# A change to a kernel

A Trainium2 kernel in raw Bass. Each change is traced through the code before it is run; then its result is given, and at the end why.

## The inputs

The reference program's inputs, by name, type and shape:

~~~text
L0_attn_x: float32 [2, 2048, 256]
L0_attn_norm_w: float32 [256]
L0_attn_in_proj_w: float32 [1024, 256]
L0_attn_conv_w: float32 [512, 4]
L0_attn_conv_b: float32 [512]
L0_attn_x_proj_w: float32 [48, 512]
L0_attn_dt_proj_w: float32 [512, 16]
L0_attn_dt_proj_b: float32 [512]
L0_attn_A_log: float32 [512, 16]
L0_attn_D: float32 [512]
L0_attn_out_proj_w: float32 [256, 512]
L0_ffn_w1_w: float32 [1024, 256]
L0_ffn_w1_s: float32 [1024]
L0_ffn_w2_w: float32 [1024, 256]
L0_ffn_w2_s: float32 [1024]
L0_ffn_h1_w: float32 [1024, 1024]
L0_ffn_h1_s: float32 [1024]
L0_ffn_h2_w: float32 [1024, 1024]
L0_ffn_h2_s: float32 [1024]
L0_ffn_w3_w: float32 [256, 1024]
L0_ffn_w3_s: float32 [256]
~~~

## The kernel

This version passes the check below. Parts that the changes do not touch are left out, as marked.

~~~python
from contextlib import ExitStack
import concourse.bass as bass
from concourse import mybir
ALU = mybir.AluOpType
ACT = mybir.ActivationFunctionType
AX = mybir.AxisListType
F32 = mybir.dt.float32
F32R = mybir.dt.float32r
I32 = mybir.dt.int32
P = 128
T = 256
TT = T // P
LN_EPS = 1e-5
RMS_EPS = 1.1920928955078125e-07
LN_EXP = "natural_log_exp_and_others"
class Steps:
    def __init__(self, sem, names):
        self.sem, self.names = sem, list(names)
        self.per_chunk = len(self.names)
    def at(self, chunk, name):
        return chunk * self.per_chunk + (2 * self.per_chunk + self.names.index(name) + 1)
    def piece(self, chunk, index):
        return chunk * (16 * self.per_chunk) + index * 16 + (2 * self.per_chunk + 1) * 16
def build(nc, x, in_proj, x_proj, dt_proj, out_proj, w1, w2, h1, h2, w3, cols, w3_s, out):
    B, L, DM = x.shape
    R, DI = dt_proj.shape
    N = (x_proj.shape[1] - R) // 2
    HID = w1.shape[1]
    CONV = 4
    DT, KM, HM = DI // P, DM // P, HID // P
    CHUNKS = B * L // T
    PER_SEQ = L // T
    assert B == 2 and PER_SEQ % 2 == 0 and N % 2 == 0 and (DT, KM, HM, TT) == (4, 2, 8, 2) and DM == T
    at, col_at = 0, {}
# ... lines 35 to 39 left out
    x_in = x.rearrange("b (c t p) d -> (b c) p t d", t=TT, p=P)
    x_out = out.rearrange("b (c t p) d -> (b c) p t d", t=TT, p=P)
    ctx = ExitStack()
    with ctx:
# ... lines 44 to 47 left out
        def sem(name):
            return ctx.enter_context(nc.semaphore(name))
# ... lines 50 to 62 left out
        A = sb("A", [P, DT * N])
        ident = sb("ident", [P, P])
        ones = sb("ones", [P, 1])
        xh = sb("xh", [P, TT, DM])
# ... lines 67 to 74 left out
        hn = e_sp[:, 0:2, :]
        hT = e_sp[:, 2:4, :]
        dtx = xdbl[AT_DT:AT_DT + R, :]
        all_stats = sb("stats", [P, 3, TT, 6])
        hstat, tstat, fstat = (all_stats[:, i, :, :] for i in range(3))
        moments = sb("moments", [P, 3, TT, 2])
        hmv, tmv, fmv = (moments[:, i, :, :] for i in range(3))
        hsm = sb("hsm", [P, 12, TT])
        LOADS, PER_LOAD = 8, N // 8
# ... lines 84 to 88 left out
        CONSTS = (-1.0, -0.5, 1.5, LN_EPS, RMS_EPS)
        consts = sb("consts", [P, len(CONSTS), TT])
        minus_one, minus_half, three_halves, ln_eps, rms_eps = (consts[:, i, :] for i in range(len(CONSTS)))
        carry = sb("carry", [P, N, DT])
        first_decay = sb("first_decay", [P, N, DT])
# ... lines 94 to 105 left out
        mr = [sb(f"mr{i}", [P, 2, TT]) for i in range(2)]
# ... lines 107 to 119 left out
        hP = [pb(f"hP{i}", [P, 2, T]) for i in range(2)]
        fP = [pb(f"fP{i}", [P, 2, T]) for i in range(2)]
# ... lines 122 to 129 stand in the diff
        acc_vec = Steps(sem("acc_vec"), [f"y{t}_{n}" for n in range(N) for t in range(TT)])
        tail_vec = Steps(sem("tail_vec"),
# ... lines 132 to 139 stand in the diff
        tail_act = Steps(sem("tail_act"),
                         ["o_base", "o_norm", "xf", "xf_hi"] + [f"a{m}" for m in range(HM)]
                         + ["silu1", "silu0", "hi0_1", "hi0_0"] + [f"h1_{m}" for m in range(HM - 1)]
                         + ["gelu1_0", f"h1_{HM - 1}", "hi1_0", "gelu1_1", "hi1_1"])
        end_act = Steps(sem("end_act"), [f"h2_{m}" for m in range(HM - 1)]
                        + ["gelu2_0", f"h2_{HM - 1}", "hi2_0", "gelu2_1", "hi2_1", "w3", "norm"])
        head_pe = Steps(sem("head_pe"), ["hT", "z0", "z1", "u0", "u1", "xp", "cT", "d0", "d1"])
        turn_pe = Steps(sem("turn_pe"), [f"t{t}_{n}" for n in range(N) for t in range(TT)])
        tail_pe = Steps(sem("tail_pe"),
                        ["yT0", "yT1", "out", "xfT"] + [f"a{i}" for i in range(HM // 2)] + [f"b{i}" for i in B_ORDER]
                        + [f"h1_{m}" for m in range(HM)])
# ... lines 151 to 157 stand in the diff
        scan_pool = Steps(sem("scan_pool"), [f"{k}{n}" for n in range(N) for k in ("product", "dBu")])
        tail_pool = Steps(sem("tail_pool"), ["x1", "lo0_1", "lo0_0"])
        end_pool = Steps(sem("end_pool"), ["lo1_0", "lo1_1", "lo2_0", "lo2_1", "out", "sum"])
        xh_in = Steps(sem("xh_in"), ["dma"] * 15 + ["landed"])
        xt_in = Steps(sem("xt_in"), ["dma"] * 15 + ["landed"])
        b_stored = Steps(sem("b_stored"), ["dma"] * 15 + ["landed"])
        b_in = [Steps(sem(f"b_in{i}"), range(LOADS // 2)) for i in range(2)]
        out_stored = Steps(sem("out_stored"), ["dma"] * 15 + ["landed"])
        tail_piece_in = Steps(sem("tail_piece_in"), range(TAIL_PIECES))
        tail_piece_used = Steps(sem("tail_piece_used"), range(TAIL_PIECES))
        end_piece_in = Steps(sem("end_piece_in"), range(END_PIECES))
        end_piece_used = Steps(sem("end_piece_used"), range(END_PIECES))
# ... lines 170 to 186 left out
        def start(eng, *steps):
            for s in steps:
                eng.sem_inc(s.sem, 2 * s.per_chunk)
        def iterate(engine, body):
            body(-1, 1, head=True, prepare=True)
            body(0, 0, scan=True, head=True)
            body(1, 1, scan=True, head=True, tail=True)
            with engine.Fori(0, CHUNKS // 2 - 2) as j:
                body(j * 2 + 2, 0, scan=True, head=True, tail=True, end=True,
                     seq_start=(j * 2 == PER_SEQ - 2), j=j)
                body(j * 2 + 3, 1, scan=True, head=True, tail=True, end=True,
                     head_seq_start=(j * 2 == PER_SEQ - 4))
            body(CHUNKS - 2, 0, scan=True, head=True, tail=True, end=True)
            body(CHUNKS - 1, 1, scan=True, tail=True, end=True)
# ... lines 201 to 206 stand in the diff
            return [s for s in range(len(STAGES))
                    if (c, hs) == ((-1, (20, 22, 27, 29)[s]) if s < 4 else (0, 1 + (s - 4) * 8 // 5))]
# ... lines 209 to 219 left out
        def ring(par, use):
            return fP[(par + USES.index(use)) % 2]
        def last_reader(c, use, tail=True, end=True):
# ... lines 223 to 246 left out
        def _(sp):
# ... lines 248 to 261 left out
            def load_stage(s):
                w, src, k = STAGES[s]
                if s >= 3:
                    sp.wait_ge(stage_counted, s - 2)
                rows = src.rearrange("(k p) n -> p k n", p=P)
                n = SC // src.shape[1]
                sp.dma_start(staging[s % 3].rearrange("p (k n) -> p k n", k=n), rows[:, k:k + n, :])\
                  .then_inc(stage_in[s % 3], 16)
            for s in range(3):
                load_stage(s)
            some_lo = [None]
            def tiles_of(layer):
                return layer.rearrange("(q k p) (m n) -> m q p k n", k=2, p=P, n=P)
            pairs = HM // 2
# ... lines 276 to 281 stand in the diff
                if end:
                    with sp.If(some_lo[0] != 0):
                        with sp.Fori(0, HM) as m:
                            for q in range(pairs):
                                sp.wait_ge(tail_piece_used.sem, tail_piece_used.at(c - 2, TAIL_PIECES - 1))
                                sp.wait_ge(end_piece_used.sem, end_piece_used.at(c - 2, 0) - 1 + q + m * pairs)
                                sp.dma_start(piece, tiles_of(h2)[m, q]).then_inc(end_piece_in.sem, 16)
# ... lines 289 to 296 left out
                if tail:
                    with sp.If(some_lo[0] != 0):
# ... lines 299 to 302 left out
                        for half in (1, 0):
                            with sp.Fori(0, HM // 2) as m:
                                sp.wait_ge(tail_piece_used.sem,
                                           tail_piece_used.at(c - 1, HM + (1 - half) * HM // 2) - 1 + m)
                                sp.dma_start(piece, tiles_of(w2)[half * HM // 2 + m, 0]).then_inc(tail_piece_in.sem, 16)
# ... lines 308 to 312 left out
                    with sp.Else():
                        sp.nop()
# ... lines 315 to 323 stand in the diff
                if prepare:
                    for s in range(3, len(STAGES)):
                        load_stage(s)
            iterate(sp, body)
# ... lines 328 to 334 stand in the diff
                pool.memset(consts[:, i, :], v).then_inc(carry_clear, 1)
            pool.wait_ge(carry_clear, 2 + len(CONSTS))
# ... lines 337 to 342 left out
            def root(steps, c, names, w, g, s, r):
                w_, h_, g_, s_, sw_, n_, r_ = names
                pool.wait_ge(steps.sem, steps.at(c, w_))
                pool.tensor_tensor(r, w, minus_half, ALU.mult).then_inc(steps.sem, 1)
                pool.tensor_tensor(g, w, minus_half, ALU.pow).then_inc(steps.sem, 1)
                pool.wait_ge(steps.sem, steps.at(c, g_))
                pool.tensor_tensor(s, g, g, ALU.mult).then_inc(steps.sem, 1)
                pool.wait_ge(steps.sem, steps.at(c, s_))
                pool.tensor_tensor(s, s, r, ALU.mult).then_inc(steps.sem, 1)
                pool.wait_ge(steps.sem, steps.at(c, sw_))
                pool.tensor_tensor(s, s, three_halves, ALU.add).then_inc(steps.sem, 1)
                pool.wait_ge(steps.sem, steps.at(c, n_))
                pool.tensor_tensor(r, s, g, ALU.mult).then_inc(steps.sem, 1)
                pool.wait_ge(steps.sem, steps.at(c, r_))
            def normal(steps, c, mark, mv, sm, row):
                w, g, s, m = (sm[:, i, :] for i in range(row + 2, row + 6))
                names = [mark + k for k in ROOT]
                pool.tensor_tensor(m, mv[:, :, 0], minus_one, ALU.mult).then_inc(steps.sem, 1)
                pool.tensor_tensor(w, mv[:, :, 1], ln_eps, ALU.add).then_inc(steps.sem, 1)
                root(steps, c, names[1:8], w, g, s, sm[:, row, :])
                pool.tensor_tensor(sm[:, row + 1, :], m, sm[:, row, :], ALU.mult).then_inc(steps.sem, 1)
# ... lines 364 to 378 left out
            def carry_in(c, half, first):
                rows = slice(half * N // 2, (half + 1) * N // 2)
                def clear():
                    pool.wait_ge(head_act.sem, head_act.at(c, "first_decay"))
# ... lines 383 to 386 left out
                def decayed():
                    pool.wait_ge(head_act.sem, head_act.at(c, "first_decay"))
                    pool.wait_ge(carry_act.sem, carry_act.at(c - 1, f"h{(half + 1) * N // 2 - 1}"))
                    pool.wait_ge(scan_pool.sem, scan_pool.at(c - 1, f"dBu{(half + 1) * N // 2 - 1}"))
                    pool.tensor_tensor(carried[:, rows, :], carry[:, rows, :], first_decay[:, rows, :],
                                       ALU.mult).then_inc(carry_pool.sem, 1)
                if isinstance(first, bool):
# ... lines 394 to 397 left out
                else:
                    with pool.If(first):
                        clear()
# ... lines 401 to 426 stand in the diff
                    pool.wait_ge(A_made, 2)
                    pool.tensor_tensor(first_decay[:, :, :], A[:, :].rearrange("p (d n) -> p n d", n=N),
                                       delta[hp][:, None, :, 0].broadcast_to([P, N, DT]),
# ... lines 430 to 436 stand in the diff
                pool.wait_ge(act_steps.sem, act_steps.at(c, name))
                return pool.tensor_tensor(Glo[:, rows, :], Rw[:, rows, :], Ghi[:, rows, :].bitcast(F32), ALU.subtract)
            def tail_step(f, fp, hs):
                if hs in (5, 8):
                    s, row = ("o", 0) if hs == 5 else ("x", 6)
                    pool.wait_ge(tail_vec.sem, tail_vec.at(f, f"{s}_aggr"))
                    normal(tail_ln, f, f"{s}_", tmv, tsm, row)
                if hs == 7:
                    pool.wait_ge(tail_act.sem, tail_act.at(f, "o_norm"))
                    pool.wait_ge(out_stored.sem, out_stored.at(f - 2, "landed"))
                    pool.tensor_tensor(x1[fp][:, :, :], xt[:, :, :], o[:, :, :], ALU.add).then_inc(tail_pool.sem, 1)
                if hs == 20:
                    low_part(tail_act, f, "hi0_1", 1).then_inc(tail_pool.sem, 1)
                if hs == 22:
                    low_part(tail_act, f, "hi0_0", 0).then_inc(tail_pool.sem, 1)
            def end_step(g, gp, hs):
# ... lines 453 to 456 left out
                if hs == 16:
                    pool.wait_ge(end_act.sem, end_act.at(g, "w3"))
                    pool.wait_ge(late_in, 16 * LATE)
                    pool.tensor_tensor(o[:, :, :], o[:, :, :], s_3[:, None, :].broadcast_to([P, TT, DM]),
                                       ALU.mult).then_inc(end_pool.sem, 1)
                if hs == 18:
                    pool.wait_ge(end_vec.sem, end_vec.at(g, "aggr"))
                    normal(end_ln, g, "", fmv, fsm, 0)
                if hs == 20:
                    pool.wait_ge(end_act.sem, end_act.at(g, "norm"))
                    pool.tensor_tensor(x1[gp][:, :, :], x1[gp][:, :, :], o[:, :, :], ALU.add).then_inc(end_pool.sem, 1)
            def body(c, par, scan=False, head=False, tail=False, end=False, prepare=False,
                     seq_start=None, head_seq_start=None, j=None):
                for hs in range(HALVES):
                    n = hs // 2
                    if scan and hs == 9:
# ... lines 473 to 490 stand in the diff
            start(pe, head_pe, turn_pe, tail_pe, end_pe, tail_piece_used, end_piece_used)
            pe.wait_ge(ident_made, 3)
# ... lines 493 to 498 left out
            def split_products(dst, w, cols_, hi, lo, ks, used, landed, chunk, piece, second=None):
# ... lines 500 to 520 left out
            def turn(c, par, n, t):
                if t == 0:
                    pe.wait_ge(scan_vec.sem, scan_vec.at(c, f"d23_{n}"))
                if n > 0:
                    pe.wait_ge(acc_vec.sem, acc_vec.at(c, f"y{t}_{n - 1}"))
                else:
                    pe.wait_ge(acc_vec.sem, acc_vec.at(c - 1, f"y{t}_{N - 1}"))
                for d in range(DT):
                    mm = pe.transpose(sT[t][:, d * P:(d + 1) * P], S[slot(par, n)][:, d, t * P:(t + 1) * P],
# ... lines 530 to 547 stand in the diff
                        m = (2 * q + d + DT) % (2 * DT)
                        mm = products(hP[(q + 1) % 2][:, d, :], lambda k: w_in[:, k, m * P:(m + 1) * P],
                                      lambda k: hT[:, k, :], KM)
                    mm.then_inc(head_pe.sem, 1)
                if hs == 20:
                    pe.wait_ge(head_act.sem, head_act.at(h, "silu1"))
                    products(hP[1][0:XC, 0, :], lambda k: w_x[:, k, :], lambda k: uc[hp][:, k, :],
                             DT).then_inc(head_pe.sem, 1)
                if hs == 22:
                    pe.wait_ge(head_act.sem, head_act.at(h, "dtx"))
# ... lines 558 to 560 left out
                    mm.then_inc(head_pe.sem, 1)
# ... lines 562 to 623 left out
            def tail_step(f, fp, hs):
# ... lines 625 to 679 left out
            def body(c, par, scan=False, head=False, tail=False, end=False, prepare=False,
                     seq_start=None, head_seq_start=None, j=None):
                for hs in range(HALVES):
# ... lines 683 to 703 left out
                    if isinstance(c, int) and c == 1 and hs == 0:
                        pe.wait_ge(flag_set, 2)
                        some_lo[0] = pe.value_load(some_inexact[0:1, 0:1], min_val=0, max_val=1)
# ... lines 707 to 713 stand in the diff
            act.preload_act_table_set(LN_EXP)
            act.activation(A[:, :], c_("A_log", 0, DT * N), ACT.Exp).then_inc(A_made, 1)
# ... lines 716 to 718 left out
            def round_stage(s):
                w, src, k = STAGES[s]
                n = SC // src.shape[1]
                act.wait_ge(stage_in[s % 3], 16 * (s // 3 + 1))
# ... lines 723 to 728 stand in the diff
                    act.wait_ge(scan_vec.sem, scan_vec.at(c, f"{read}{n - 1}"))
                else:
                    act.wait_ge(scan_vec.sem, scan_vec.at(c - 1, f"{read}{N - 1}"))
                for i in range(2):
                    d = 2 * half + i
                    a = act.activation(dA[half][:, i, 1:], delta[par][:, d, 1:], ACT.Exp,
                                       scale=A[:, d * N + n:d * N + n + 1])
                a.then_inc(decay_act.sem, 1)
            def keep(c, par, n):
                act.wait_ge(scan_vec.sem, scan_vec.at(c, f"d23_{n}"))
                act.copy(carry[:, n, :], S[slot(par, n)][:, :, T - 1]).then_inc(carry_act.sem, 1)
            def store_B(h, hp):
                act.wait_ge(head_act.sem, head_act.at(h, "dtx"))
# ... lines 742 to 746 left out
                    act.wait_ge(b_stored.sem, b_stored.at(h, "landed"))
# ... lines 748 to 755 left out
            def normed(dst, src, sm, r):
                for t in range(TT):
                    a = act.activation(dst[:, t, :], src[:, t, :], ACT.Identity,
                                       scale=sm[:, r, t:t + 1], bias=sm[:, r + 1, t:t + 1])
                return a
            def halo(h, first):
                ahead, last = u_ext[:, :, 0:CONV - 1], u_ext[:, :, T:T + CONV - 1]
                def clear():
                    act.wait_ge(carry_clear, 2)
                    act.wait_ge(head_vec.sem, head_vec.at(h - 1, "tap2"))
                    act.copy(ahead, zeros[:, :, None].broadcast_to([P, DT, CONV - 1])).then_inc(head_act.sem, 1)
                def shift():
                    act.wait_ge(head_vec.sem, head_vec.at(h - 1, "tap2"))
                    act.copy(ahead, last).then_inc(head_act.sem, 1)
                if isinstance(first, bool):
# ... lines 771 to 774 left out
                else:
                    with act.If(first):
# ... lines 777 to 804 stand in the diff
                        a = act.activation(u, u, ACT.Identity,
                                           scale=c_("conv_w", d * CONV + CONV - 1), bias=c_("conv_b", d))
                    a.then_inc(head_act.sem, 1)
                if hs == 21:
                    act.wait_ge(head_pe.sem, head_pe.at(h, "xp"))
                    act.wait_ge(head_pe.sem, head_pe.at(h - 1, "cT"))
                    act.wait_ge(b_stored.sem, b_stored.at(h - 1, "landed"))
                    act.copy(xdbl[:, :], hP[1][0:XC, 0, :]).then_inc(head_act.sem, 1)
                if hs == 22:
                    store_B(h, hp)
                if hs == 22:
                    act.wait_ge(head_pe.sem, head_pe.at(h, "cT"))
                    act.wait_ge(acc_vec.sem, acc_vec.at(h - 2, f"y{TT - 1}_{N - 1}"))
                    act.copy(CT[hp][:, :, :], hP[1][:, 1, 0:TT * XC].rearrange("p (t n) -> p t n", t=TT)[:, :, AT_C:XC])\
                       .then_inc(head_act.sem, 1)
                if hs in (23, 24):
                    q = hs - 23
                    act.wait_ge(head_pe.sem, head_pe.at(h, f"d{q}"))
                    for i in range(2):
                        d = 2 * q + i
                        act.activation(delta[hp][:, d, :], hP[q][:, i, :], ACT.Relu, bias=c_("dt_b", d))
                        a = act.activation(hP[q][:, i, :], hP[q][:, i, :], ACT.Abs, bias=c_("dt_b", d))
                    a.then_inc(head_act.sem, 1)
                if hs == 24:
                    act.wait_ge(head_act.sem, head_act.at(h, "v1"))
                    for q in range(2):
                        a = act.activation(hP[q][:, :, :], hP[q][:, :, :], ACT.Exp, scale=-1.0)
# ... lines 832 to 840 stand in the diff
                        a = act.activation(hP[q][:, :, :], hP[q][:, :, :], ACT.Ln, bias=1.0)
                    a.then_inc(head_act.sem, 1)
            def silus(h, hp, f, fp, head, tail):
                if tail:
                    act.wait_ge(tail_act.sem, tail_act.at(f, f"a{HM - 1}"))
                    for i in (1, 0):
                        half = slice(i * HM // 2, (i + 1) * HM // 2)
                        act.activation(Rw[:, half, :], Rw[:, half, :], ACT.Silu).then_inc(tail_act.sem, 1)
                if head:
                    act.wait_ge(head_vec.sem, head_vec.at(h, "tap2"))
                    for q in range(2):
                        act.activation(uc[hp][:, 2 * q:2 * q + 2, :], hP[(q + 1) % 2][:, :, :],
                                       ACT.Silu).then_inc(head_act.sem, 1)
                    act.wait_ge(head_act.sem, head_act.at(h, "z1"))
                    act.activation(z[hp][:, :, :], z[hp][:, :, :], ACT.Silu).then_inc(head_act.sem, 1)
                act.preload_act_table_set(LN_EXP)
            def tail_step(f, fp, hs):
# ... lines 858 to 863 stand in the diff
                    normed(o, o, tsm, 0).then_inc(tail_act.sem, 1)
                if hs == 10:
                    act.wait_ge(tail_ln.sem, tail_ln.at(f, "x_nmr"))
                    normed(o, x1[fp], tsm, 6).then_inc(tail_act.sem, 1)
                if hs == 14:
                    act.wait_ge(tail_pe.sem, tail_pe.at(f, "xfT"))
                    act.copy(xfT_hi, ring(1 - fp, "xfT")[:, :, :]).then_inc(tail_act.sem, 1)
                if hs in (16, 17):
                    if hs == 16:
                        act.wait_ge(end_pool.sem, end_pool.at(f - 1, "lo2_1"))
                    for i in (2 * hs - 32, 2 * hs - 31):
                        act.wait_ge(tail_pe.sem, tail_pe.at(f, f"a{i}"))
                        for t in range(2):
                            m = 2 * i + t
                            act.activation(Rw[:, m, :], ring(1 - fp, f"a{i}")[:, t, :], ACT.Copy,
                                           scale=c_("w1_s", m)).then_inc(tail_act.sem, 1)
                if hs in (20, 22):
                    half = 1 if hs == 20 else 0
                    rows = slice(half * HM // 2, (half + 1) * HM // 2)
                    if hs == 20:
                        act.wait_ge(end_pe.sem, end_pe.at(f - 1, "w3"))
                    act.wait_ge(tail_vec.sem, tail_vec.at(f, f"b{(half + 1) * HM // 2 - 1}"))
                    act.copy(Ghi[:, rows, :], Rw[:, rows, :]).then_inc(tail_act.sem, 1)
                if 25 <= hs < 32:
                    m = hs - 25
# ... lines 889 to 894 stand in the diff
            def gelu(c, steps, done, half):
                rows = slice(half * HM // 2, (half + 1) * HM // 2)
                act.wait_ge(steps.sem, steps.at(c, done))
                act.activation(Rw[:, rows, :], Rw[:, rows, :], ACT.Gelu).then_inc(steps.sem, 1)
            def round_half(c, steps, done, half):
                rows = slice(half * HM // 2, (half + 1) * HM // 2)
                act.wait_ge(steps.sem, steps.at(c, done))
# ... lines 902 to 914 stand in the diff
                if 4 <= hs < 12:
                    m = hs - 4
                    if m == 0:
                        act.wait_ge(end_pool.sem, end_pool.at(g, "lo1_1"))
                    if m == HM - 1:
                        gelu(g, end_act, f"h2_{HM // 2 - 1}", 0)
                    scaled(g, end_act, end_pe, f"h2_{m}", m, ring(gp, f"h2_{m}"), c_("h2_s", m))
                if hs == 11:
                    round_half(g, end_act, "gelu2_0", 0)
                    gelu(g, end_act, f"h2_{HM - 1}", 1)
# ... lines 925 to 929 left out
                    act.wait_ge(end_ln.sem, end_ln.at(g, "nmr"))
                    normed(o, o, fsm, 0).then_inc(end_act.sem, 1)
            def body(c, par, scan=False, head=False, tail=False, end=False, prepare=False,
                     seq_start=None, head_seq_start=None, j=None):
                for hs in range(HALVES):
# ... lines 935 to 943 left out
                    if head and hs >= HALVES - 2:
                        front(c + 1, 1 - par, 0, hs % 2)
                    if end:
                        end_step(c - 2, par, hs)
                    if tail:
# ... lines 949 to 962 stand in the diff
            def mark_stage(s):
                w, src, k = STAGES[s]
# ... lines 965 to 968 left out
            def stats(steps, c, names, src, stat, mv):
                for t in range(TT):
                    a = dve.bn_stats(stat[:, t, :], src[:, t, :])
                a.then_inc(steps.sem, 1)
                dve.wait_ge(steps.sem, steps.at(c, names[0]))
                dve.memset(gate[:, :], 0.0)
                for t in range(TT):
                    a = dve.bn_aggr(mv[:, t, :], stat[:, t, :])
                a.then_inc(steps.sem, 1)
            def back(c, par, n, half):
# ... lines 979 to 981 left out
                dve.wait_ge(decay_act.sem, decay_act.at(c, f"{('e01_', 'e23_')[half]}{n}"))
                pair = s[:, 2 * half:2 * half + 2, :].rearrange("p d t -> p (d t)")
                a = dve.tensor_tensor_scan(pair, dA[half][:, :, :].rearrange("p d t -> p (d t)"), pair, 0.0,
                                           ALU.mult, ALU.add)
                a.then_inc(scan_vec.sem, 1)
            def gather(c, par, n, t):
                dve.wait_ge(turn_pe.sem, turn_pe.at(c, f"t{t}_{n}"))
                y, w = acc[:, t, :], CT[par][:, t, n:n + 1]
                if n == 0:
                    dve.wait_ge(head_act.sem, head_act.at(c, "ct"))
                    dve.wait_ge(tail_pe.sem, tail_pe.at(c - 1, "yT1"))
                    a = dve.tensor_scalar(y, sT[t][:, :], w, None, ALU.mult)
                else:
# ... lines 995 to 1006 stand in the diff
                        dve.wait_ge(head_vec.sem, head_vec.at(h, f"tap{k - 1}"))
                    for d in range(DT):
                        u = hP[(d // 2 + 1) % 2][:, d % 2, :]
                        a = dve.scalar_tensor_tensor(u, u_ext[:, d, k:k + T], c_("conv_w", d * CONV + k), u,
                                                     ALU.mult, ALU.add)
                    a.then_inc(head_vec.sem, 1)
                if hs == 25:
                    dve.wait_ge(head_act.sem, head_act.at(h, "e"))
                    for q in range(2):
                        a = dve.tensor_scalar(X[hp][:, 2 * q:2 * q + 2, :], hP[q][:, :, :], 1.0, -1.0, ALU.add, ALU.add)
                    a.then_inc(head_vec.sem, 1)
                    dve.wait_ge(head_vec.sem, head_vec.at(h, "t1"))
# ... lines 1019 to 1036 left out
            def tail_step(f, fp, hs, head):
                if hs == 2:
                    for i in range(2):
                        dve.wait_ge(tail_pe.sem, tail_pe.at(f, f"yT{i}"))
                        for d in (2 * i, 2 * i + 1):
                            y = ring(1 - fp, f"yT{i}")[:, d % 2, :]
                            a = dve.scalar_tensor_tensor(y, uc[fp][:, d, :], c_("D", d), y, ALU.mult, ALU.add)
                        a.then_inc(tail_vec.sem, 1)
                    for i in range(2):
                        dve.wait_ge(tail_vec.sem, tail_vec.at(f, f"y_d{i}"))
                        dve.tensor_tensor(z[fp][:, 2 * i:2 * i + 2, :], ring(1 - fp, f"yT{i}")[:, :, :],
                                          z[fp][:, 2 * i:2 * i + 2, :], ALU.mult).then_inc(tail_vec.sem, 1)
                if hs == 5:
                    dve.wait_ge(tail_act.sem, tail_act.at(f, "o_base"))
                    dve.wait_ge(tail_pe.sem, tail_pe.at(f, "out"))
                    dve.tensor_tensor(o[:, :, :], ring(1 - fp, "out")[:, :, :], o[:, :, :],
                                      ALU.add).then_inc(tail_vec.sem, 1)
                    dve.wait_ge(tail_vec.sem, tail_vec.at(f, "o_add"))
                    stats(tail_vec, f, ("o_stats", "o_aggr"), o, tstat, tmv)
                if hs == 8:
                    dve.wait_ge(tail_pool.sem, tail_pool.at(f, "x1"))
                    stats(tail_vec, f, ("x_stats", "x_aggr"), x1[fp], tstat, tmv)
                if hs in (19, 21):
                    for i in B_ORDER[hs - 19:hs - 17]:
                        dve.wait_ge(tail_act.sem, tail_act.at(f, f"silu{2 * i // (HM // 2)}"))
                        dve.wait_ge(tail_pe.sem, tail_pe.at(f, f"b{i}"))
                        for t in range(2):
                            m = 2 * i + t
                            dve.scalar_tensor_tensor(Rw[:, m, :], ring(1 - fp, f"b{i}")[:, t, :], c_("w2_s", m),
                                                     Rw[:, m, :], ALU.mult, ALU.mult).then_inc(tail_vec.sem, 1)
# ... lines 1067 to 1070 left out
            def body(c, par, scan=False, head=False, tail=False, end=False, prepare=False,
                     seq_start=None, head_seq_start=None, j=None):
                for hs in range(HALVES):
# ... lines 1074 to 1081 left out
                    else:
                        if scan and n >= 1:
                            gather(c, par, n - 1, 0)
                        if tail and n == 0:
                            gather(c - 1, 1 - par, N - 1, 0)
                            gather(c - 1, 1 - par, N - 1, 1)
                    if tail and hs == 15:
                        split_input(c - 1, 1 - par)
                    if end:
                        end_step(c - 2, par, hs)
                    if tail:
# ... lines 1093 to 1098 stand in the diff
                        mark_stage(s)
                    if isinstance(c, int) and c == 0 and hs == HALVES - 1:
                        dve.wait_ge(stage_counted, len(STAGES))
                        dve.tensor_reduce(inexact[:, 0:1], counts, AX.X, ALU.add).then_inc(flag_set, 1)
# ... lines 1103 to 1108 stand in the diff
    import concourse.bacc as _bacc
    from concourse import mybir as _mybir
# ... lines 1111 to 1113 left out
    A, F = "L0_attn_", "L0_ffn_"
# ... lines 1115 to 1135 left out
~~~

## The check

Each version is built for the chip and then run in the instruction-level simulator with its race detector on. The run must end, and the outputs must be finite and agree with the reference within bounds. A version can fail by a data race, a semaphore race, a deadlock, NaN or inf, wrong values, a read of memory that it has not written, or a refusal by the build. The simulator fills memory that was never written with NaN and refuses most reads of bytes that still belong to an earlier tile.

## Change 1, to the kernel above

~~~diff
--- before.py
+++ after.py
@@ -122,8 +122,9 @@
         def c_(name, i, n=1):
             return col[:, col_at[name] + i:col_at[name] + i + n]
         B_ORDER = [(i + HM // 4) % (HM // 2) for i in range(HM // 2)]
+        ahead_vec = Steps(sem("ahead_vec"), ["x_stats", "x_aggr"])
         head_vec = Steps(sem("head_vec"),
-                         ["x_stats", "x_aggr", "tap0", "tap1", "tap2",
+                         ["hT", "tap0", "tap1", "tap2",
                           "t1", "res", "log1p", "delta"])
         scan_vec = Steps(sem("scan_vec"),
                          [f"{k}{n}" for n in range(N) for k in ("d01_", "d23_")])
@@ -132,8 +133,9 @@
                          ["y_d0", "y_d1", "yz0", "yz1", "o_add", "o_stats", "o_aggr", "x_stats", "x_aggr", "xf_lo"] + [f"b{m}" for i in B_ORDER for m in (2 * i, 2 * i + 1)])
         end_vec = Steps(sem("end_vec"),
                         ["stats", "aggr"])
+        ahead_act = Steps(sem("ahead_act"), ["hn"])
         head_act = Steps(sem("head_act"),
-                         ["hn", "hT", "halo", "z0", "z1", "u0", "u1", "cbase", "silu0", "silu1",
+                         ["halo", "z0", "z1", "u0", "u1", "cbase", "silu0", "silu1",
                           "zs", "dtx", "ct", "v0", "v1", "e", "l", "first_decay"])
         decay_act = Steps(sem("decay_act"), [f"{k}{n}" for n in range(N) for k in ("e01_", "e23_")])
         carry_act = Steps(sem("carry_act"), [f"h{n}" for n in range(N)])
@@ -151,7 +153,8 @@
         end_pe = Steps(sem("end_pe"), [f"h2_{m}" for m in range(HM)] + ["w3"])
         head_pool = Steps(sem("head_pool"), ["first_rate", "X"])
         ROOT = ["minus", "w", "h", "g", "s", "sw", "n", "r", "nmr"]
-        head_ln = Steps(sem("head_ln"), ROOT + ["q1", "q2", "w2", "h2", "g2", "s2", "sw2", "n2", "r2", "r12", "nmr12", "mr"])
+        ahead_ln = Steps(sem("ahead_ln"), ROOT + ["q1", "q2", "w2", "h2", "g2", "s2", "sw2", "n2", "r2", "r12", "nmr12"])
+        mr_pool = Steps(sem("mr_pool"), ["mr"])
         tail_ln = Steps(sem("tail_ln"), [f"{s}_{k}" for s in "ox" for k in ROOT])
         end_ln = Steps(sem("end_ln"), ROOT)
         carry_pool = Steps(sem("carry_pool"), ["low", "high"])
@@ -201,6 +204,8 @@
             body(CHUNKS, 0, tail=True, end=True)
             body(CHUNKS + 1, 1, end=True)
         HALVES = 2 * N
+        def another(c):
+            return not (isinstance(c, int) and c + 2 >= CHUNKS)
         def stages_at(c, hs):
             if not isinstance(c, int) or c > 0:
                 return []
@@ -276,6 +281,9 @@
             piece = w_piece[:, :].rearrange("p (k n) -> p k n", k=2)
             def body(c, par, scan=False, head=False, tail=False, end=False, prepare=False,
                      seq_start=None, head_seq_start=None, j=None):
+                if head and another(c):
+                    sp.wait_ge(ahead_act.sem, ahead_act.at(c + 1, "hn"))
+                    sp.dma_start(xh[:, :, :], x_in[c + 2]).then_inc(xh_in.sem, 16)
                 if isinstance(c, int) and c == 1:
                     sp.wait_ge(flag_set, 2)
                     some_lo[0] = sp.value_load(some_inexact[0:1, 0:1], min_val=0, max_val=1)
@@ -315,9 +323,6 @@
                 if end:
                     sp.wait_ge(end_pool.sem, end_pool.at(c - 2, "sum"))
                     sp.dma_start(x_out[c - 2], x1[par][:, :, :]).then_inc(out_stored.sem, 16)
-                if head and not (isinstance(c, int) and c + 2 >= CHUNKS):
-                    sp.wait_ge(head_act.sem, head_act.at(c + 1, "hn"))
-                    sp.dma_start(xh[:, :, :], x_in[c + 2]).then_inc(xh_in.sem, 16)
                 if scan:
                     sp.wait_ge(tail_pool.sem, tail_pool.at(c - 1, "x1"))
                     sp.dma_start(xt[:, :, :], x_in[c]).then_inc(xt_in.sem, 16)
@@ -328,7 +333,7 @@
             sp.wait_ge(out_stored.sem, out_stored.at(CHUNKS - 1, "landed"))
         @block.gpsimd
         def _(pool):
-            start(pool, head_ln, tail_ln, end_ln, head_pool, carry_pool, scan_pool, tail_pool, end_pool)
+            start(pool, ahead_ln, mr_pool, tail_ln, end_ln, head_pool, carry_pool, scan_pool, tail_pool, end_pool)
             pool.memset(carry[:, :, :], 0.0).then_inc(carry_clear, 1)
             pool.memset(zeros[:, :], 0.0).then_inc(carry_clear, 1)
             for i, v in enumerate(CONSTS):
@@ -401,26 +406,26 @@
                     with pool.Else():
                         decayed()
                 pool.wait_ge(carry_pool.sem, carry_pool.at(c, ("low", "high")[half]))
+            def ahead_step(h):
+                pool.wait_ge(ahead_vec.sem, ahead_vec.at(h, "x_aggr"))
+                normal(ahead_ln, h, "", hmv, hsm, 0)
+                r1, m, q, r2 = hsm[:, 0, :], hsm[:, 5, :], hsm[:, 6, :], hsm[:, 9, :]
+                pool.tensor_tensor(q, r1, r1, ALU.mult).then_inc(ahead_ln.sem, 1)
+                pool.wait_ge(ahead_ln.sem, ahead_ln.at(h, "q1"))
+                pool.tensor_tensor(q, q, hmv[:, :, 1], ALU.mult).then_inc(ahead_ln.sem, 1)
+                pool.wait_ge(ahead_ln.sem, ahead_ln.at(h, "q2"))
+                pool.tensor_tensor(q, q, rms_eps, ALU.add).then_inc(ahead_ln.sem, 1)
+                root(ahead_ln, h, ["w2", "h2", "g2", "s2", "sw2", "n2", "r2"], q, hsm[:, 7, :], hsm[:, 8, :], r2)
+                pool.tensor_tensor(hsm[:, 10, :], r1, r2, ALU.mult).then_inc(ahead_ln.sem, 1)
+                pool.wait_ge(ahead_ln.sem, ahead_ln.at(h, "r12"))
+                pool.tensor_tensor(hsm[:, 11, :], m, hsm[:, 10, :], ALU.mult).then_inc(ahead_ln.sem, 1)
             def head_step(h, hp, hs, first):
-                if hs == 3:
-                    pool.wait_ge(head_vec.sem, head_vec.at(h, "x_aggr"))
-                    normal(head_ln, h, "", hmv, hsm, 0)
                 if hs == 4:
-                    r1, m, q, r2 = hsm[:, 0, :], hsm[:, 5, :], hsm[:, 6, :], hsm[:, 9, :]
-                    pool.tensor_tensor(q, r1, r1, ALU.mult).then_inc(head_ln.sem, 1)
-                    pool.wait_ge(head_ln.sem, head_ln.at(h, "q1"))
-                    pool.tensor_tensor(q, q, hmv[:, :, 1], ALU.mult).then_inc(head_ln.sem, 1)
-                    pool.wait_ge(head_ln.sem, head_ln.at(h, "q2"))
-                    pool.tensor_tensor(q, q, rms_eps, ALU.add).then_inc(head_ln.sem, 1)
-                    root(head_ln, h, ["w2", "h2", "g2", "s2", "sw2", "n2", "r2"], q, hsm[:, 7, :], hsm[:, 8, :], r2)
-                    pool.tensor_tensor(hsm[:, 10, :], r1, r2, ALU.mult).then_inc(head_ln.sem, 1)
-                    pool.wait_ge(head_ln.sem, head_ln.at(h, "r12"))
-                    pool.tensor_tensor(hsm[:, 11, :], m, hsm[:, 10, :], ALU.mult).then_inc(head_ln.sem, 1)
-                    pool.wait_ge(head_ln.sem, head_ln.at(h, "nmr"))
+                    pool.wait_ge(ahead_ln.sem, ahead_ln.at(h, "nmr"))
                     pool.wait_ge(tail_act.sem, tail_act.at(h - 2, "o_base"))
                     pool.tensor_tensor(mr[hp][:, :, :], hsm[:, 0:2, :],
                                        zeros[:, 0:2 * TT].rearrange("p (a t) -> p a t", t=TT),
-                                       ALU.add).then_inc(head_ln.sem, 1)
+                                       ALU.add).then_inc(mr_pool.sem, 1)
                 if hs == 28:
                     pool.wait_ge(head_vec.sem, head_vec.at(h, "delta"))
                     pool.wait_ge(carry_pool.sem, carry_pool.at(h - 1, "high"))
@@ -430,7 +435,7 @@
                                        ALU.mult).then_inc(head_pool.sem, 1)
                     pool.tensor_tensor(X[hp][:, :, :], delta[hp][:, :, :], uc[hp][:, :, :],
                                        ALU.mult).then_inc(head_pool.sem, 1)
-                if hs == 29:
+                if hs == 30:
                     carry_in(h, 0, first)
             def low_part(act_steps, c, name, half):
                 rows = slice(half * HM // 2, (half + 1) * HM // 2)
@@ -473,18 +478,19 @@
                         carry_in(c, 1, False if seq_start is None else seq_start)
                     if end and hs in (1, 13):
                         end_step(c - 2, par, hs)
-                    if tail and hs in (5, 7):
-                        tail_step(c - 1, 1 - par, hs)
                     if scan and hs % 2 == 1 and n + 2 < N:
                         front(c, par, n + 2)
                     if end and hs not in (1, 13):
                         end_step(c - 2, par, hs)
-                    if tail and hs not in (5, 7):
+                    if tail:
                         tail_step(c - 1, 1 - par, hs)
                     if head:
                         head_step(c + 1, 1 - par, hs, prepare if head_seq_start is None else head_seq_start)
+                    if head and another(c) and hs == 17:
+                        ahead_step(c + 2)
                     if head and hs >= HALVES - 2:
                         front(c + 1, 1 - par, hs - (HALVES - 2))
+            ahead_step(0)
             iterate(pool, body)
         @block.tensor
         def _(pe):
@@ -530,18 +536,17 @@
                                       ident[:, :])
                 mm.then_inc(turn_pe.sem, 1)
             def head_step(h, hp, hs):
-                if hs == 8:
-                    pe.wait_ge(head_act.sem, head_act.at(h, "hn"))
+                if hs == 0:
+                    pe.wait_ge(ahead_act.sem, ahead_act.at(h, "hn"))
                     pe.wait_ge(head_vec.sem, head_vec.at(h - 1, "delta"))
                     for k in range(KM):
                         for t in range(TT):
                             mm = pe.transpose(hP[0][:, k, t * P:(t + 1) * P], hn[:, t, k * P:(k + 1) * P],
                                               ident[:, :])
                     mm.then_inc(head_pe.sem, 1)
-                if 10 <= hs < 14:
-                    q = hs - 10
+                for q in {2: (0, 1), 5: (2,), 6: (3,)}.get(hs, ()):
                     if q == 0:
-                        pe.wait_ge(head_act.sem, head_act.at(h, "hT"))
+                        pe.wait_ge(head_vec.sem, head_vec.at(h, "hT"))
                     elif q >= 2:
                         pe.wait_ge(head_act.sem, head_act.at(h, ("z0", "z1")[q - 2]))
                     for d in range(2):
@@ -707,7 +712,7 @@
             iterate(pe, body)
         @block.scalar
         def _(act):
-            start(act, head_act, decay_act, carry_act, tail_act, end_act, b_stored, b_in[0], b_in[1])
+            start(act, ahead_act, head_act, decay_act, carry_act, tail_act, end_act, b_stored, b_in[0], b_in[1])
             for landed in b_in:
                 act.sem_inc(landed.sem, 30 * (LOADS // 2))
             act.wait_ge(cols_in, 16)
@@ -723,6 +728,8 @@
                 act.copy(w[:, k:k + n, :], staging[s % 3].rearrange("p (k n) -> p k n", k=n)).then_inc(stage_hi, 1)
             def front(c, par, n, half):
                 if half == 0 and n == 0:
+                    act.wait_ge(head_pool.sem, head_pool.at(c, "first_rate"))
+                    act.activation(first_decay[:, :, :], first_decay[:, :, :], ACT.Exp).then_inc(head_act.sem, 1)
                     act.wait_ge(gaps_zero, 2)
                 read = ("d01_", "d23_")[half]
                 if n >= 1:
@@ -777,28 +784,22 @@
                         clear()
                     with act.Else():
                         shift()
+            def ahead_step(h):
+                act.wait_ge(ahead_ln.sem, ahead_ln.at(h, "nmr12"))
+                act.wait_ge(head_pe.sem, head_pe.at(h - 1, "hT"))
+                normed(hn, xh, hsm, 10).then_inc(ahead_act.sem, 1)
             def head_step(h, hp, hs, first):
-                if hs == 6:
-                    act.wait_ge(head_ln.sem, head_ln.at(h, "nmr12"))
-                    normed(hn, xh, hsm, 10).then_inc(head_act.sem, 1)
-                if hs == 9:
-                    act.wait_ge(head_pe.sem, head_pe.at(h, "hT"))
-                    for k in range(KM):
-                        a = act.activation(hT[:, k, :], hP[0][:, k, :], ACT.Copy, scale=c_("norm_w", k))
-                    a.then_inc(head_act.sem, 1)
-                if hs == 10:
+                if hs == 4:
                     halo(h, first)
-                if hs in (11, 12):
-                    q = hs - 11
-                    if q == 0:
-                        act.wait_ge(tail_pe.sem, tail_pe.at(h - 2, "out"))
-                    act.wait_ge(head_pe.sem, head_pe.at(h, f"z{q}"))
-                    act.copy(z[hp][:, 2 * q:2 * q + 2, :], hP[(q + 1) % 2][:, :, :]).then_inc(head_act.sem, 1)
-                if hs in (13, 14):
-                    q = hs - 13
+                    act.wait_ge(tail_pe.sem, tail_pe.at(h - 2, "out"))
+                    for q in range(2):
+                        act.wait_ge(head_pe.sem, head_pe.at(h, f"z{q}"))
+                        act.copy(z[hp][:, 2 * q:2 * q + 2, :], hP[(q + 1) % 2][:, :, :]).then_inc(head_act.sem, 1)
+                if hs in (6, 7):
+                    q = hs - 6
                     act.wait_ge(head_pe.sem, head_pe.at(h, f"u{q}"))
                     act.copy(u_ext[:, 2 * q:2 * q + 2, CONV - 1:], hP[(q + 1) % 2][:, :, :]).then_inc(head_act.sem, 1)
-                if hs == 14:
+                if hs == 7:
                     act.wait_ge(head_act.sem, head_act.at(h, "u1"))
                     for d in range(DT):
                         u = hP[(d // 2 + 1) % 2][:, d % 2, :]
@@ -832,9 +833,6 @@
                     a.then_inc(head_act.sem, 1)
                 if hs in (24, 28):
                     load_B(h, hp, (hs - 24) // 4)
-                if hs == 29:
-                    act.wait_ge(head_pool.sem, head_pool.at(h, "first_rate"))
-                    act.activation(first_decay[:, :, :], first_decay[:, :, :], ACT.Exp).then_inc(head_act.sem, 1)
                 if hs == 26:
                     act.wait_ge(head_vec.sem, head_vec.at(h, "res"))
                     for q in range(2):
@@ -858,6 +856,7 @@
                 if hs == 2:
                     act.wait_ge(xt_in.sem, xt_in.at(f, "landed"))
                     act.wait_ge(end_pool.sem, end_pool.at(f - 2, "sum"))
+                    act.wait_ge(mr_pool.sem, mr_pool.at(f, "mr"))
                     normed(o, xt, mr[fp], 0).then_inc(tail_act.sem, 1)
                 if hs == 6:
                     act.wait_ge(tail_ln.sem, tail_ln.at(f, "o_nmr"))
@@ -889,6 +888,13 @@
                     if m == 0:
                         act.wait_ge(tail_pool.sem, tail_pool.at(f, "lo0_0"))
                     scaled(f, tail_act, tail_pe, f"h1_{m}", m, ring(1 - fp, f"h1_{m}"), c_("h1_s", m))
+                if hs == 31:
+                    m = HM - 1
+                    gelu(f, tail_act, f"h1_{HM // 2 - 1}", 0)
+                    scaled(f, tail_act, tail_pe, f"h1_{m}", m, ring(1 - fp, f"h1_{m}"), c_("h1_s", m))
+                    round_half(f, tail_act, "gelu1_0", 0)
+                    gelu(f, tail_act, f"h1_{m}", 1)
+                    act.preload_act_table_set(LN_EXP)
             def scaled(c, steps, products, name, m, bank, scale):
                 act.wait_ge(products.sem, products.at(c, name))
                 act.activation(Rw[:, m, :], bank[:, 0, :], ACT.Copy, scale=scale).then_inc(steps.sem, 1)
@@ -902,13 +908,6 @@
                 act.copy(Ghi[:, rows, :], Rw[:, rows, :]).then_inc(steps.sem, 1)
             def end_step(g, gp, hs):
                 if hs == 0:
-                    m = HM - 1
-                    gelu(g, tail_act, f"h1_{HM // 2 - 1}", 0)
-                    scaled(g, tail_act, tail_pe, f"h1_{m}", m, ring(1 - gp, f"h1_{m}"), c_("h1_s", m))
-                    round_half(g, tail_act, "gelu1_0", 0)
-                    gelu(g, tail_act, f"h1_{m}", 1)
-                    act.preload_act_table_set(LN_EXP)
-                if hs == 1:
                     round_half(g, tail_act, "gelu1_1", 1)
                 if hs == 12:
                     round_half(g, end_act, "gelu2_1", 1)
@@ -949,14 +948,17 @@
                         tail_step(c - 1, 1 - par, hs)
                     if head:
                         head_step(c + 1, 1 - par, hs, prepare if head_seq_start is None else head_seq_start)
+                    if head and another(c) and hs == 28:
+                        ahead_step(c + 2)
                     if hs == 18:
                         silus(c + 1, 1 - par, c - 1, 1 - par, head, tail)
                     for s in stages_at(c, hs):
                         round_stage(s)
+            ahead_step(0)
             iterate(act, body)
         @block.vector
         def _(dve):
-            start(dve, head_vec, scan_vec, acc_vec, tail_vec, end_vec)
+            start(dve, ahead_vec, head_vec, scan_vec, acc_vec, tail_vec, end_vec)
             for half in range(2):
                 dve.memset(dA[half][:, :, :], 0.0).then_inc(gaps_zero, 1)
             dve.wait_ge(cols_in, 16)
@@ -995,12 +997,17 @@
                     dve.wait_ge(acc_vec.sem, acc_vec.at(c, f"y{t}_{n - 1}"))
                     a = dve.scalar_tensor_tensor(y, sT[t][:, :], w, y, ALU.mult, ALU.add)
                 a.then_inc(acc_vec.sem, 1)
+            def ahead_step(h):
+                dve.wait_ge(xh_in.sem, xh_in.at(h, "landed"))
+                stats(ahead_vec, h, ("x_stats", "x_aggr"), xh, hstat, hmv)
             def head_step(h, hp, hs):
-                if hs == 3:
-                    dve.wait_ge(xh_in.sem, xh_in.at(h, "landed"))
-                    stats(head_vec, h, ("x_stats", "x_aggr"), xh, hstat, hmv)
-                if hs in (15, 16, 17):
-                    k = hs - 15
+                if hs == 1:
+                    dve.wait_ge(head_pe.sem, head_pe.at(h, "hT"))
+                    for k in range(KM):
+                        a = dve.tensor_scalar(hT[:, k, :], hP[0][:, k, :], c_("norm_w", k), None, ALU.mult)
+                    a.then_inc(head_vec.sem, 1)
+                if hs in (11, 12, 13):
+                    k = hs - 11
                     if k == 0:
                         dve.wait_ge(head_act.sem, head_act.at(h, "cbase"))
                     else:
@@ -1093,6 +1100,8 @@
                         tail_step(c - 1, 1 - par, hs, head)
                     if head:
                         head_step(c + 1, 1 - par, hs)
+                    if head and another(c) and hs == 16:
+                        ahead_step(c + 2)
                     if prepare and hs == HALVES - 1:
                         dve.wait_ge(late_in, 16 * LATE)
                     for s in stages_at(c, hs):
@@ -1103,6 +1112,7 @@
                         dve.wait_ge(flag_set, 1)
                         dve.tensor_scalar(some_inexact[:, :], inexact[:, 0:1], 0.0, None,
                                           ALU.is_gt).then_inc(flag_set, 1)
+            ahead_step(0)
             iterate(dve, body)
 def kernel(**inputs):
     import numpy as _np
~~~

### Trace

1. Hunks, in order.
- Names: new `ahead_vec`, `ahead_act`, `ahead_ln` and `mr_pool`. `head_vec` gains "hT" and `head_act` loses "hn"/"hT".
- `another(c)` guards the look-ahead work.
- SP: the `xh` load moves to the top of the body.
- Pool: statistics move to `ahead_step` (hs 17, for c+2), `mr` stays at hs 4, `carry_in(h, 0)` moves from hs 29 to 30, and tail steps 5 and 7 follow `front`.
- PE: hT moves to hs 0, z0/z1 to hs 2, u0 to hs 5, u1 to hs 6 (banks `hP[0]`, `hP[1]`).
- Act: `hn` is written at hs 28 for c+2. Halo and z copies are at hs 4, u at 6 and 7, `first_decay` in `front` n=0, and the gelu1 group at tail hs 31.
- DVE: stats at hs 16 for c+2, hT copy at hs 1, taps at 11 to 13.

2. Are the counts right? `ahead_step(0)` runs once, then bodies -1, 0, 1, ... produce h = 1, 2, 3, and so on. The loop's last body, c = CHUNKS-3, produces CHUNKS-1; c = CHUNKS-2 has `another` false. Each chunk 0..CHUNKS-1 therefore gets one full set. `ahead_ln` holds 9 + 11 = 20 names and the increments are 9, 3, 6 for the second root (r, g, s, s, s, r), and 2: 20. `mr_pool` gets one. Every new semaphore appears in a `start`. The counts close.

3. Can the `xh` load overwrite live data? SP in body -1 waits `ahead_act.at(0, "hn")`, then loads chunk 1. DVE in body -1 at hs 16 waits `xh_in.at(1, "landed")`. The hn wait follows `nmr12`, hence bn_stats of chunk 0. In a middle body c=4, SP waits hn of chunk 5, written by Act in body 3, and loads chunk 6. No cycle appears.

4. `hsm` and `hmv` reuse. Pool computes chunk h+1 only after `ahead_vec.at(h+1, "x_aggr")`. That follows the landing of xh, which follows `ahead_act.at(h, "hn")`, so rows 10 and 11 are already read. Rows 0:2 are read by Pool's own `mr` at hs 4, before hs 17, and `root` waits for `ahead_ln` at "w", issued after `mr`, before it writes row 0. `mr[fp]` now has its explicit wait `mr_pool.at(f, "mr")`. These hold.

5. PSUM. PE hs 0 writes `hP[0]` after `head_vec.at(h - 1, "delta")`. DVE hs 1 waits `head_pe.at(h, "hT")`, reads `hP[0]` and increments "hT". PE hs 2 waits on that, then writes z0 into `hP[1]` and z1 into `hP[0]`. u0 waits z0's copy and u1 waits z1's. No two engines meet in a bank. DVE's `tensor_scalar` from PSUM to SBUF with one tensor input is legal.

6. Deadlock around z: Act hs 4 waits `tail_pe.at(h - 2, "out")`, that is chunk c-1 in the same body. PE's u0 at hs 5 waits z0. PE's "out" depends on yz1 (DVE hs 2); its hs is in left-out lines. DVE's reader is at hs 5. Nothing printed makes a cycle.

7. `first_decay`: Act runs it at hs 30 in `front`, after Pool's `first_rate` at hs 28. Pool's `carry_in` at hs 30 waits for it. Act does not wait on that carry before the increment. The order of names ("l", then "first_decay") is kept.

8. gelu1 at tail hs 31: m = 6, then gelu1_0, h1_7, hi1_0, gelu1_1, in the order of the `tail_act` names. `hi1_0` overwrites `Ghi[0:4]` only after `scaled` waited for h1_7's products. `gelu1_1` waits h1_7's copy. `hi1_1` follows at end hs 0. This closes on the printed lines; PE's placement of h1_7 is unseen.

9. What else lives under `hn`? `hn = e_sp[:, 0:2, :]` and `hT = e_sp[:, 2:4, :]` are a view of a four-by-T buffer, the shape of the softplus temporaries. Its softplus accesses, if it has any, would be in DVE's left-out lines 1019 to 1036, between "t1", "res", "log1p" and "delta". Act destroys the exponential in `hP` by `Ln` after "res", so a residual kept for "log1p" has to sit in SBUF until after "l". `e_sp` is the natural place by name and size, though that line is not printed.

10. Formerly what ordered `hn` of chunk h after softplus of h-1? `hn` waited `nmr12`, which follows `x_aggr`, issued by DVE at hs 3 of the next body, behind "delta" on that queue. Now `x_aggr` of c+2 is at hs 16, before the softplus of c+1 at hs 25 onward. The removed order must come from elsewhere. Act's new waits are `ahead_ln.at(h, "nmr12")` and `head_pe.at(h - 1, "hT")`; both are met long before hs 25.

11. A middle body, c=4: Act's scan fronts wait `scan_vec` counts of DVE scans near hs 27 and 28. The Trainium skill gives DVE as strict FIFO, so such a count can cover softplus steps issued before it. The call lines (935 to 943) are left out, but this can close the steady trips.

12. The first trip, body(-1, 1, head=True, prepare=True): `scan` is false, so no front waits at hs 28. Act issues `Ln` at hs 26 and increments "l". It then does `round_stage(2)` at hs 27, whose printed wait is a staging DMA, and `load_B` at hs 28, whose waits are left out. Then `ahead_step(1)` writes `e_sp[:, 0:2, :]`. DVE meanwhile waits "l" and performs "log1p" and "delta" of chunk 0. The wait that formerly covered "delta", `head_pool.at(c, "first_rate")`, was at hs 29 and is now at hs 30, also after the write. No printed wait orders a DVE read of `e_sp` there, if there is one, against Act's write.

13. Weighing: counts, PSUM order, statistics reuse and gelu order hold on the printed lines. The open place is the write of `hn` into `e_sp` in body -1 while the softplus of chunk 0 may still read it. The order is missing on every schedule, so the race detector would report it before any value is compared. The uncertainty is the left-out DVE lines and `load_B`. The forecast is a data race on `e_sp`.

Verdict before the run: it fails with a data race (chance of passing: 36 in 100).

### Result

The version deadlocked.

~~~text
DeadlockException: Deadlock detected!
simulate(): machine quiescent with 35 timeline(s) still parked — deadlock:
  core 0 I-103: parked on SemWait { wait: SyncWait { sync_type: semaphore, id: 143, ant_name: Some("stage_counted"), wait_mode: sem_ge_imm, wait_value: Some(15), wait_reg: None }, receive_overhead_ns: 0 }
  core 0 I-12234: parked on SemWait { wait: SyncWait { sync_type: semaphore, id: 102, ant_name: Some("scan_vec"), wait_mode: sem_ge_imm, wait_value: Some(82), wait_reg: None }, receive_overhead_ns: 8 }
  core 0 I-14498: parked on SemWait { wait: SyncWait { sync_type: semaphore, id: 125, ant_name: Some("xh_in"), wait_mode: sem_ge_imm, wait_value: Some(80), wait_reg: None }, receive_overhead_ns: 7 }
[cut]
~~~

## Trying a fix

The message, cut after three waits, shows `stage_counted` 15, `scan_vec` 82 and `xh_in` 80. Only SP's `load_stage(17)` asks for `s - 2` = 15. That needs stage 14 counted, which `stages_at` puts at body 0, hs 17. DVE stops first at hs 16, in `ahead_step(2)`: 2*16 + 32 + 16 = 80. Chunk 2's load heads SP's body 0, behind body -1's `prepare` loop, so each side waits for the other. `scan_vec` 82 is `d23_8` of chunk 0, queued behind DVE's stop. The added hs 16 `ahead_step` call set it off. The load can be issued inside the stage loop, once `hn` of chunk 1 is reachable: before stage 7 it needs only body -1's work. Step 12's missing order on `e_sp` likely remains, so `hn` gets a wait on "delta".

~~~diff
--- before.py
+++ after.py
@@ -282,5 +282,5 @@
             def body(c, par, scan=False, head=False, tail=False, end=False, prepare=False,
                      seq_start=None, head_seq_start=None, j=None):
-                if head and another(c):
+                if head and another(c) and not (isinstance(c, int) and c == 0):
                     sp.wait_ge(ahead_act.sem, ahead_act.at(c + 1, "hn"))
                     sp.dma_start(xh[:, :, :], x_in[c + 2]).then_inc(xh_in.sem, 16)
@@ -329,4 +329,7 @@
                 if prepare:
                     for s in range(3, len(STAGES)):
+                        if s == 7:
+                            sp.wait_ge(ahead_act.sem, ahead_act.at(c + 2, "hn"))
+                            sp.dma_start(xh[:, :, :], x_in[c + 3]).then_inc(xh_in.sem, 16)
                         load_stage(s)
             iterate(sp, body)
@@ -788,4 +791,5 @@
                 act.wait_ge(ahead_ln.sem, ahead_ln.at(h, "nmr12"))
                 act.wait_ge(head_pe.sem, head_pe.at(h - 1, "hT"))
+                act.wait_ge(head_vec.sem, head_vec.at(h - 1, "delta"))
                 normed(hn, xh, hsm, 10).then_inc(ahead_act.sem, 1)
             def head_step(h, hp, hs, first):
~~~

Loads 3 to 6 need at most `stage_counted` 4, reached at PE's hs 30 of body -1, and `hn` of chunk 1 comes at hs 28. Chunk 2 is then loaded once, before stage 7, and body 0 skips it, so the `xh_in` count is unchanged. The "delta" wait could close a cycle only if DVE reached it behind Act's later work; the former `first_rate` wait at hs 29 makes that unlikely. Unseen lines and races hidden behind the deadlock remain the risk. Chance of passing: 72 in 100.

The patched version passed the check.

The run confirms that moving chunk 2's load before stage 7 removes the deadlock; the patched version was not run on a chip. That part cures the fault and keeps the look-ahead. The added "delta" wait was never run alone: its need rests on supposed left-out uses of `e_sp`, so it may be more order than needed, and it gives up any overlap of the `hn` write with the previous chunk's softplus. "queued behind DVE's stop" is also a guess: the scan calls in DVE's `body` are left out.

## Why change 1 failed

The deciding rule comes from the code: each engine runs its block in program order, so a load at the top of body 0 stands behind every wait in body -1's stage loop. Before the change, chunk 2's load stood behind that loop too, but its statistics came in body 1 at hs 3, after every mark of body 0.

A chip would likely hang as well (not run): the Trainium skill's page "DMA: Bandwidth & Descriptors" says that semaphore waits happen on the issuing sequencer before dispatch, so the load is never issued.

The trace in hindsight. Step 3 went wrong. It tried body -1 and c=4, then wrote "No cycle appears", skipping body 0, the first trip whose load stands behind the `prepare` loop. It never checked whether SP can reach the top of its body 0 before DVE stops for that load. Printed lines show that it cannot: `sp.wait_ge(stage_counted, s - 2)`, the formula in `stages_at`, and DVE's `hs == 16`. Chunk 1, needed in body -1 at hs 16, is loaded ahead of the `prepare` loop, so the trip that was tried could not show the fault.

Step 12 said only that no printed wait orders the supposed DVE read of `e_sp` against Act's write, and that holds for the printed lines. Step 13 went beyond it with "The order is missing on every schedule", though step 9 had only inferred the softplus use of `e_sp` and the waits of `load_B` are left out. The first result names no race. The patched version orders the `hn` write after "delta", so its pass does not show whether that wait was needed.

To carry over. When a consumer is moved earlier, find its load in the issuing queue and, for every kind of trip, the peeled ones included, check every wait standing before that load against what the consumer's engine has done by then.
